# A change to a kernel

A Trainium2 kernel in raw Bass. Each change is traced through the code before it is run; then its result is given, and at the end why.

## The inputs

From the reference program:

~~~python
kernel_name = 'mk_flamingo_gated_d4_seqx_r8_b4f111'
~~~

The reference program's inputs, by name, type and shape:

~~~text
x: float32 [16, 128, 128]
ctx_1024: float32 [16, 128, 128]
mask_BxS2_bk0: bool [16, 128]
mask_Bx1xSxS2_ik1: int32 [16, 1, 128, 128]
mask_Bx1x1xS2_ik0: int32 [16, 1, 1, 128]
g_xattn: float32 [4]
g_ffn: float32 [4]
L0_xattn_ln_x_g: float32 [128]
L0_xattn_ln_x_b: float32 [128]
L0_xattn_ln_l_g: float32 [128]
L0_xattn_ln_l_b: float32 [128]
L0_xattn_q_gamma: float32 [64]
L0_xattn_k_gamma: float32 [64]
L0_xattn_W_q: float32 [128, 128]
L0_xattn_W_kv: float32 [128, 256]
L0_xattn_W_out: float32 [128, 128]
L0_xattn_b_out: float32 [128]
L0_ffn_gate_weight: float32 [16, 128]
L0_ffn_expert_up: float32 [16, 128, 64]
L0_ffn_expert_down: float32 [16, 64, 128]
L0_ffn_shared_up: float32 [128, 256]
L0_ffn_shared_down: float32 [256, 128]
L1_xattn_Wq: float32 [128, 1024]
L1_xattn_Wk: float32 [128, 1024]
L1_xattn_Wv: float32 [128, 1024]
L1_xattn_Wo: float32 [1024, 128]
L1_xattn_bo: float32 [128]
L1_ffn_W_fc: float32 [512, 128]
L1_ffn_b_fc: float32 [512]
L1_ffn_A_fc: float32 [16, 128]
L1_ffn_B_fc: float32 [512, 16]
L1_ffn_W_proj: float32 [128, 512]
L1_ffn_b_proj: float32 [128]
L1_ffn_A_proj: float32 [16, 512]
L1_ffn_B_proj: float32 [128, 16]
L2_xattn_Wq: float32 [128, 128]
L2_xattn_bq: float32 [128]
L2_xattn_Wk: float32 [128, 128]
L2_xattn_bk: float32 [128]
L2_xattn_Wv: float32 [128, 128]
L2_xattn_bv: float32 [128]
L2_xattn_Wo: float32 [128, 128]
L2_xattn_bo: float32 [128]
L2_ffn_gate_w: float32 [8, 128]
L2_ffn_expert_w: float32 [8, 128, 128]
L2_ffn_expert_b: float32 [8, 128]
L2_ffn_combine_w: float32 [128, 128]
L3_xattn_wq: float32 [128, 128]
L3_xattn_bq: float32 [128]
L3_xattn_wk: float32 [128, 128]
L3_xattn_bk: float32 [128]
L3_xattn_wv: float32 [128, 128]
L3_xattn_bv: float32 [128]
L3_xattn_wo: float32 [128, 128]
L3_xattn_bo: float32 [128]
L3_ffn_gate_weight: float32 [32, 128]
L3_ffn_e_score_correction_bias: float32 [32]
L3_ffn_experts_gate_up: float32 [32, 128, 128]
L3_ffn_experts_down: float32 [32, 128, 64]
L3_ffn_shared_gate_w: float32 [128, 128]
L3_ffn_shared_up_w: float32 [128, 128]
L3_ffn_shared_down_w: float32 [128, 128]
~~~

## The kernel

This version passes the check below. Parts that the changes do not touch are left out, as marked.

~~~python
import concourse.bass as bass
from concourse import mybir
from contextlib import ExitStack
F32 = mybir.dt.float32
BF16 = mybir.dt.bfloat16
I32 = mybir.dt.int32
U8 = mybir.dt.uint8
ALU = mybir.AluOpType
ACT = mybir.ActivationFunctionType
AX = mybir.AxisListType
P = 128
NB = 16
T = NB * P
GB = 4
NG = NB // GB
GT = GB * P
LN_EPS = 1e-5
# ... lines 18 to 50 left out
class Kernel:
    def __init__(self, nc, ctx, dram, out):
        self.nc, self.ctx, self.dram, self.out = nc, ctx, dram, out
        self.psum = ctx.enter_context(nc.psum_tensor("psum", [P, 8, 512], F32))
        self.bank = [self.psum[:, i, :] for i in range(8)]
        sb = self.sb
        self.x = sb("x", [P, T])
        self.xnt = sb("xnt", [P, T])
        self.ctx_tok = sb("ctx_tok", [P, T])
        self.ctxt = sb("ctxt", [P, T])
        self.big = [sb(f"big{i}", [P, T]) for i in range(3)]
        self.negb = sb("negb", [P, T])
        self.mask16 = self.negb[:, 0:T // 2].bitcast(BF16)
        self.ident = sb("ident", [P, P])
        self.headmask8 = sb("headmask8", [P, 16])
        self.headmask64 = sb("headmask64", [P, 2])
        self.headmask4 = sb("headmask4", [P, 4])
        self.ones8 = sb("ones8", [P, 4, 32])
        self.ident16 = sb("ident16", [P, P], BF16)
        self.gated_bo = sb("gated_bo", [P, 4, P])
        self.pick = sb("pick", [96, NB, P], BF16)
        self.mask3i = sb("mask3i", [96, P], I32)
        self.mask3f = sb("mask3f", [96, 2, P])
        self.mask3p = sb("mask3p", [96, 2, P], BF16)
        self.cols = sb("cols", [P, NCOL])
        self.rows = sb("rows", [P, NROW])
        self.gate = sb("gate", [P, 8])
        self.gbias = sb("gbias", [P, 8])
        self.minus_half = sb("minus_half", [P, NB])
        self.mv = sb("mv", [P, NB * 2])
        self.bn = sb("bn", [P, 2 * 6])
        self.x_new = sb("x_new", [P, 2, P])
        self.mv_new = sb("mv_new", [P, 2, 2])
        self.rstd = sb("rstd", [P, 5 * NB])
        self.mask0 = sb("mask0", [P, T], U8)
        self.mask2 = sb("mask2", [P, T], I32)
        self.w = {}
        self.sels = sb("sels", [P, 2048], BF16)
        self.combt = sb("combt", [P, T], BF16)
        self.own, self.cleared = [], []
        self.work = sb("work", [P, 13 * 1024])
        self.xn = self.work[:, 0:T]
        self.tail_bias = {0: "b_out0"}
    def sb(self, name, shape, dt=F32):
        return self.ctx.enter_context(self.nc.sbuf_tensor(name, shape, dt))
    def sem(self, name):
        one = self.nc.alloc_semaphore(name)
        self.own.append(one)
        return one
    def stage(self, make, *args, **named):
        self.own = []
        make(self, *args, **named)
        for one in self.own:
            self.nc.gpsimd.sem_clear(one)
        for one in self.cleared:
            self.nc.release_semaphore(one)
        self.cleared = self.own
# ... lines 108 to 130 left out
    def __init__(self, k):
        self.k, self.at = k, 0
    def take(self, words, pattern=None, **sizes):
        a = self.k.work[:, self.at:self.at + words]
        self.at += words
        assert self.at <= 13 * 1024, self.at
        return a.rearrange(pattern, **sizes) if pattern else a
# ... lines 138 to 246 left out
def normalise(k, tag, src, dst, dst_t=None, gain=None, bias=None, stats=False, twice=False, loads=()):
    nc = k.nc
    chain, rooted = k.sem(f"{tag}_chain"), k.sem(f"{tag}_std")
    normed, turned, copied = k.sem(f"{tag}_normed"), k.sem(f"{tag}_turned"), k.sem(f"{tag}_copied")
    mv = k.mv[:, :].rearrange("p (b two) -> p b two", two=2)
    var, std, r, t, r2 = (k.rstd[:, n * NB:(n + 1) * NB] for n in range(5))
    with nc.Block() as block:
# ... lines 254 to 256 left out
        def _(dve):
            done = [0]
            def link(ins):
                done[0] += 1
                ins.then_inc(chain, 1)
                dve.wait_ge(chain, done[0])
            if stats:
                bn = k.work[:, 12 * 1024:12 * 1024 + 6 * NB].rearrange("p (b c) -> p b c", b=NB)
                for b in range(NB):
                    ins = dve.bn_stats(bn[:, b, :], src[:, b * P:(b + 1) * P])
                link(ins)
                for b in range(NB):
                    ins = dve.bn_aggr(mv[:, b, :], bn[:, b, :])
# ... lines 270 to 293 left out
        def _(act):
# ... lines 295 to 299 left out
            if dst_t is not None:
                for g in range(NG):
                    act.wait_ge(turned, g + 1)
                    act.activation(dst_t[:, g * GT:(g + 1) * GT], k.bank[g][:, :], ACT.Identity,
                                   scale=gain if gain is not None else 1.0,
                                   bias=bias if bias is not None else 0.0).then_inc(copied, 1)
# ... lines 306 to 314 left out
def residual(k, dve, sub, b, psum, added, stated, slot, n):
    xb = k.x[:, bass.ds(b * P, P)]
# ... lines 317 to 328 left out
def l0_queries_keys_values(k, lat_t, ctxn_t, qn, kl, kc, v):
    nc, bank = k.nc, k.bank
    a = Arena(k)
    sq = a.take(2 * 3 * P, "p (n c) -> p n c", n=2)
    total, root, inv = (a.take(12, "p (n h) -> p n h", n=2) for _ in range(3))
    normed = a.take(2 * 3 * P, "p (n c) -> p n c", n=2)
    S = {n: k.sem("l0p_" + n) for n in
         ("proj", "sq", "total", "root", "guard", "inv", "scaled", "turn", "copied", "sel")}
# ... lines 337 to 339 left out
    with nc.Block() as block:
# ... lines 341 to 369 left out
        def _(act):
            for n in range(NB + 2):
# ... lines 372 to 385 left out
                if n >= 2:
                    m = n - 2
                    act.wait_ge(S["turn"], m + 1)
                    for part, (dst, gamma) in enumerate(((qn, "q_gamma"), (kl, "k_gamma"),
                                                         (kc, "k_gamma"))):
                        ins = act.activation(dst[:, m * P:(m + 1) * P],
                                             bank[4 + m % 2][:, part * P:(part + 1) * P], ACT.Copy,
                                             scale=k.col(gamma))
# ... lines 394 to 422 left out
def l0_attention(k, qn, kl, kc, v):
    nc, bank, sub = k.nc, k.bank, 0
# ... lines 425 to 431 left out
    on = a.take(P)
    ot = a.take(P)
    yt = a.take(P)
    S = {n: k.sem("l0a_" + n) for n in
         ("qm", "score", "mask", "max", "exp", "turn", "pt", "pv", "inv", "on", "tail1", "ot",
          "proj", "yt", "tail2", "added", "stated")}
    per = 2
# ... lines 439 to 441 left out
    with nc.Block() as block:
# ... lines 443 to 480 left out
        def _(act):
            def step(i, j):
# ... lines 483 to 491 left out
                if at := back(i, j, 3, per, NB // per):
                    n, c = num(*at), at[1]
                    act.wait_ge(S["turn"], n + 1)
                    wait_count(act, S["pv"], n - 1)
                    act.activation(probt[:, c, :], bank[2 + c][:, :], ACT.Copy).then_inc(S["pt"], 1)
                if at := back(i, j, 0, per, NB // per):
                    n, c = num(*at), at[1]
                    wait_count(act, S["score"], n - 1)
                    for h in range(2):
                        act.activation(qm[:, c, h, :], qn[:, bass.ds(n * P, P)], ACT.Copy,
                                       scale=k.headmask64[:, h:h + 1]).then_inc(S["qm"], 1)
# ... lines 503 to 506 left out
        def _(dve):
            def step(i, j):
                if at := back(i, j, 1, per, NB // per):
# ... lines 510 to 512 left out
                    dve.tensor_tensor(s[:, :, 0:P], s[:, :, 0:P],
                                      k.negb[:, bass.ds(n * P, P)].unsqueeze(1).broadcast_to([P, 2, P]),
                                      ALU.add).then_inc(S["mask"], 1)
# ... lines 516 to 518 left out
                if at := back(i, j, 3, per, NB // per):
                    n, c = num(*at), at[1]
                    dve.wait_ge(S["exp"], (n + 1) * 2)
                    dve.reciprocal(rinv[:, c, :], rsum[:, c, :]).then_inc(S["inv"], 1)
                if at := back(i, j, 4, per, NB // per):
                    n, c = num(*at), at[1]
                    dve.wait_ge(S["inv"], n + 1)
                    dve.wait_ge(S["pv"], n + 1)
                    wait_count(dve, S["tail1"], n)
                    dve.tensor_tensor(on.rearrange("p (h c) -> p h c", h=2),
                                      bank[4][:, 0:P].rearrange("p (h c) -> p h c", h=2),
                                      rinv[:, c, :].unsqueeze(2).broadcast_to([P, 2, 64]), ALU.mult)\
                       .then_inc(S["on"], 1)
                tail.dve_add(dve, back(i, j, 7, per, NB // per))
            peeled(dve, NB // per, per, step, 8)
class Tail:
    def __init__(self, k, S, sub, num, on, ot, yt, wo, proj_bank):
        self.k, self.S, self.sub, self.num = k, S, sub, num
        self.on, self.ot, self.yt, self.wo = on, ot, yt, wo
        self.turned, self.proj, self.back = k.bank[5], k.bank[proj_bank], k.bank[7]
    def pe_turn(self, pe, at):
        if at:
            n, S = self.num(*at), self.S
            pe.wait_ge(S["on"], n + 1)
            wait_count(pe, S["ot"], n)
            if self.proj is self.turned:
                wait_count(pe, S["yt"], n)
            pe.transpose(self.turned[:, 0:P], self.on, self.k.ident[:, :]).then_inc(S["tail1"], 1)
    def act_turn(self, act, at):
        if at:
# ... lines 549 to 551 left out
            act.activation(self.ot, self.turned[:, 0:P], ACT.Copy).then_inc(S["ot"], 1)
    def pe_project(self, pe, at):
        if at:
            n, S = self.num(*at), self.S
            pe.wait_ge(S["ot"], n + 1)
# ... lines 557 to 559 left out
    def act_project(self, act, at):
        if at:
# ... lines 562 to 564 left out
            act.activation(self.yt, self.proj[:, 0:P], ACT.Identity, scale=k.gate[:, sub:sub + 1],
                           bias=k.gbias[:, sub:sub + 1]).then_inc(S["yt"], 1)
    def pe_back(self, pe, at):
        if at:
            n, S = self.num(*at), self.S
            pe.wait_ge(S["yt"], n + 1)
            wait_count(pe, S["added"], n)
            pe.transpose(self.back[:, 0:P], self.yt, self.k.ident[:, :]).then_inc(S["tail2"], 1)
    def dve_add(self, dve, at):
        if at:
# ... lines 575 to 580 stand in the diff
    qt = a.take(2 * GT, "p (n c) -> p n c", n=2)
    kt = a.take(2 * GT, "p (n c) -> p n c", n=2)
    vr = a.take(2 * GT, "p (n c) -> p n c", n=2)
# ... lines 584 to 589 left out
    ot = a.take(2 * P, "p (n c) -> p n c", n=2)
    bn = a.take(6)
    wq, wk, wv, wo = (k.w[n] for n in names)
# ... lines 593 to 599 stand in the diff
    def filled(b):
        return 3 + sum(fills(n) is not None for n in range(b))
# ... lines 602 to 604 left out
    with nc.Block() as block:
        @block.tensor
        def _(pe):
            pe.wait_ge(k.late[weights_of], k.late_count[weights_of])
            def project(g, which, out):
                s = slice(g * GT, (g + 1) * GT)
                if which == 0:
                    mm = pe.matmul(out[:, :], wk[:, :], k.ctxt[:, s], start=True, stop=True)
                elif which == 1:
                    mm = pe.matmul(out[:, :], wq[:, :], k.xnt[:, s], start=True, stop=True)
# ... lines 615 to 620 left out
            def score(b):
                c, q = b % 2, qt[:, (b // GB) % 2, (b % GB) * P:(b % GB + 1) * P]
                for half in range(2):
                    if b:
                        pe.wait_ge(S["sub"], 2 * b - 1 + half)
                    for g in (2 * half, 2 * half + 1):
                        lhs, rhs = mask_rows(b)
                        pe.matmul(bank[g][:, :].rearrange("p (i c) -> p i c", i=4), lhs,
                                  rhs.unsqueeze(1).broadcast_to([rhs.shape[0], 4, P]),
                                  start=True, stop=False)
                pe.wait_ge(S["q"], b // GB + 1)
                pe.wait_ge(S["km"], b + 1)
                for g in range(4):
                    r = slice(32 * g, 32 * g + 32)
                    mm = pe.matmul(bank[g][:, :], q[r, :], km[r, c, :, :].rearrange("p i c -> p (i c)"),
                                   start=False, stop=True)
                mm.then_inc(S["score"], 1)
            def turn(b, g):
# ... lines 639 to 644 stand in the diff
                    h = 4 * g + i
                    mm = pe.transpose(bank[4 + g % 2][:, i * P:(i + 1) * P],
                                      prob[:, b % 2, h * P:(h + 1) * P], k.ident[:, :])
                mm.then_inc(S["turn"], 1)
            def gather(b):
                pe.wait_ge(S["vp"], b + 1)
                if b:
                    pe.wait_ge(S["on"], b)
                for g in range(4):
                    pe.wait_ge(S["pt"], 4 * b + g + 1)
                    for i in range(4):
                        r, h = slice(32 * i, 32 * i + 32), 4 * g + i
# ... lines 657 to 664 left out
                mm.then_inc(S["pv"], 1)
            def out(b, fills_before):
                pe.wait_ge(S["on"], b + 1)
                if b:
                    pe.wait_ge(S["added"], b)
# ... lines 670 to 677 left out
            for b in range(NB + 1):
                if b < NB:
                    score(b)
                if b:
                    turn(b - 1, 0)
                    if at := fills(b):
                        if b >= 3:
                            pe.wait_ge(S["added"], b - 2)
                        elif b == 1:
                            pe.wait_ge(S["v"], 1)
                        if at[1] > 0:
                            pe.wait_ge(S["kq"[at[1] - 1]], at[0] + 1)
                        project(*at, bank[7])
                    turn(b - 1, 1)
                    turn(b - 1, 2)
# ... lines 693 to 700 stand in the diff
            pool.memset(vp[:, :, :], 0.0).then_inc(S["zero"], 1)
            for b in range(NB + 1):
                if b < NB:
                    if b % GB == 0:
                        pool.wait_ge(S["k"], b // GB + 1)
                    if b >= 2:
                        pool.wait_ge(S["score"], b - 1)
                    kb = kt[:, (b // GB) % 2, (b % GB) * P:(b % GB + 1) * P]
                    pool.tensor_tensor(km[:, b % 2, :, :], kb.unsqueeze(1).broadcast_to([P, 4, P]),
                                       k.headmask4[:, :].unsqueeze(2).broadcast_to([P, 4, P]),
                                       ALU.mult).then_inc(S["km"], 1)
                if b:
                    m = b - 1
                    if m % GB == 0:
                        pool.wait_ge(S["v"], m // GB + 1)
                    if m == 0:
                        pool.wait_ge(S["zero"], 1)
                    if m >= 2:
                        pool.wait_ge(S["pv"], m - 1)
                    src = vr[:, (m // GB) % 2, (m % GB) * P:(m % GB + 1) * P]
                    pool.tensor_tensor(scatter(vp[:, m % 2, :]),
                                       src.rearrange("p (g i c) -> p g i c", g=4, i=4),
                                       bv.rearrange("p (g i c) -> p g i c", g=4, i=4),
# ... lines 724 to 732 stand in the diff
                if which == 0:
                    act.activation(kt[:, g % 2, :], src[:, :], ACT.Identity, bias=bias_k).then_inc(S["k"], 1)
                elif which == 1:
                    act.activation(qt[:, g % 2, :], src[:, :], ACT.Identity, scale=scale, bias=bias_q)\
                       .then_inc(S["q"], 1)
                else:
                    act.activation(vr[:, g % 2, :], src[:, :], ACT.Copy).then_inc(S["v"], 1)
            for n, src in enumerate((bank[4], bank[5], bank[7])):
# ... lines 741 to 746 stand in the diff
                    act.activation(p, p, ACT.Exp).then_inc(S["exp"], 1)
                for g in range(4):
                    act.wait_ge(S["turn"], 4 * b + g + 1)
                    act.activation(probt[:, g, :], bank[4 + g % 2][:, :], ACT.Copy).then_inc(S["pt"], 1)
# ... lines 751 to 761 stand in the diff
                dve.wait_ge(S["added"], b + 1)
                dve.bn_stats(bn, xb).then_inc(S["stated"], 1)
                dve.wait_ge(S["stated"], 2 * b + 1)
                dve.bn_aggr(k.mv[:, 2 * b:2 * b + 2], bn).then_inc(S["stated"], 1)
            def normalise_of(b):
                dve.wait_ge(S["pv"], b + 1)
                dve.reciprocal(rinv, bank[6][:, P:2 * P]).then_inc(S["inv"], 1)
                dve.wait_ge(S["inv"], b + 1)
# ... lines 770 to 776 stand in the diff
                    s = psum[:, 2 * half:2 * half + 2, :].rearrange("p n (i c) -> p (n i) c", i=4)
                    dve.tensor_reduce(nmax[:, b % 2, 8 * half:8 * half + 8], s, AX.X, ALU.max, negate=True)\
                       .then_inc(S["max"], 1)
                if b >= 2:
                    dve.wait_ge(S["turn"], 4 * (b - 1))
                for half in range(2):
                    s = psum[:, 2 * half:2 * half + 2, :].rearrange("p n (i c) -> p (n i) c", i=4)
                    dve.wait_ge(S["max"], 2 * b + half + 1)
                    dve.tensor_tensor(prob[:, b % 2, half * 1024:(half + 1) * 1024]
                                      .rearrange("p (h c) -> p h c", c=P), s,
                                      nmax[:, b % 2, 8 * half:8 * half + 8].unsqueeze(2)
                                      .broadcast_to([P, 8, P]), ALU.add).then_inc(S["sub"], 1)
# ... lines 789 to 795 left out
def wide_attention(k, tag, out_t, loads):
    nc, bank, psum, sub = k.nc, k.bank, k.psum, 2
# ... lines 798 to 806 left out
    bn = a.take(6)
    ot = k.big[2][:, :].rearrange("p (n c) -> p n c", n=2)
# ... lines 809 to 815 stand in the diff
    def q_src(u):
        return (k.xnt if u < NB else out_t)[:, tokens(u)]
    def k_src(u):
        return (k.ctxt if u < NB else out_t)[:, tokens(u)]
    def v_src(u):
        return (k.ctxt if u < NB else k.xnt)[:, tokens(u)]
    with nc.Block() as block:
        load_into_free(k, block, loads)
        @block.tensor
        def _(pe):
# ... lines 826 to 834 left out
            def score(u, half):
                if u:
                    pe.wait_ge(S["sub"], 2 * u - 1 + half)
                pe.wait_ge(S["kq"], 4 * u + 4)
# ... lines 839 to 844 left out
            def turn(u, half):
                pe.wait_ge(S["norm"], 2 * u + half + 1)
                for t in (2 * half, 2 * half + 1):
                    if t == 0:
                        pe.wait_ge(S["v"], 2 * u + 2)
                    elif t == 1 and u:
                        pe.wait_ge(S["ot"], 2 * u)
                    elif t > 1:
                        pe.wait_ge(S["pt"], 4 * u + t - 1)
                    for n in range(4):
                        c, r = 2 * t + n // 2, n % 2
                        mm = pe.transpose(bank[4 + t % 2][:, n * P:(n + 1) * P],
                                          prob[:, u % 2, 8 * half + 4 * r + c % 4, :], k.ident[:, :])
                    mm.then_inc(S["turn"], 1)
            def gather(u, half):
                out = bank[6 - half]
                pe.wait_ge(S["pt"], 4 * u + 2 * half + 2)
                if half == 0:
                    pe.wait_ge(S["v"], 2 * u + 2)
                    if u:
                        pe.wait_ge(S["read"], u)
                else:
                    pe.wait_ge(S["pt"], 4 * u + 4)
                for c in range(4):
                    t, n = 2 * half + c // 2, 2 * (c % 2)
                    for r in range(2):
# ... lines 871 to 874 left out
                mm.then_inc(S["pv"], 1)
            def project(u):
                pe.wait_ge(S["ot"], 2 * u + 2)
                if u + 1 == U:
                    pe.wait_ge(S["read"], u)
                for c in range(8):
                    one, other = wo[:, c * P:(c + 1) * P], ot[:, u % 2, c * P:(c + 1) * P]
                    if u >= NB:
                        one, other = other, one
                    mm = pe.matmul(bank[6][:, 0:P], one, other, start=(c == 0), stop=(c == 7))
# ... lines 885 to 887 left out
            for u in range(U + 2):
                ahead = u + 1 < U
                if u < U:
                    score(u, 0)
                    score(u, 1)
                if u >= 2:
                    project(u - 2)
                if ahead:
                    if u:
                        pe.wait_ge(S["v"], 2 * u - 1)
                    fill(u + 1, 0, bank[7])
                if 1 <= u <= U:
                    turn(u - 1, 0)
                if ahead:
                    pe.wait_ge(S["kq"], 4 * u + 5)
                    fill(u + 1, 1, bank[7])
                if 1 <= u <= U:
                    turn(u - 1, 1)
                if ahead:
                    pe.wait_ge(S["kq"], 4 * u + 6)
                    fill(u + 1, 2, bank[7])
                if ahead:
# ... lines 910 to 915 stand in the diff
                if u < U:
                    if ahead:
# ... lines 918 to 941 stand in the diff
                act.wait_ge(S["fill"], 4 * u + n + 1)
                at = slice((n % 2) * 512, (n % 2) * 512 + 512)
                if n < 2:
                    act.activation(kt[:, u % 2, at], src[:, :], ACT.Copy).then_inc(S["kq"], 1)
                else:
                    act.activation(qt[:, u % 2, at], src[:, :], ACT.Copy, scale=0.125).then_inc(S["kq"], 1)
# ... lines 948 to 951 left out
            def keep_turned(u, t):
                act.wait_ge(S["turn"], 4 * u + t + 1)
                act.activation(probt[:, t, :], bank[4 + t % 2][:, :], ACT.Copy).then_inc(S["pt"], 1)
            def keep_gathered(u, half):
                act.wait_ge(S["pv"], 2 * u + half + 1)
                act.activation(ot[:, u % 2, half * 512:(half + 1) * 512], bank[6 - half][:, :], ACT.Copy)\
                   .then_inc(S["ot"], 1)
            for n in range(4):
                evict(0, n, bank[4 + n])
            for u in range(U + 1):
# ... lines 962 to 967 stand in the diff
                    keep_turned(u - 1, 0)
                    keep_turned(u - 1, 1)
                if ahead:
                    evict(u + 1, 1, bank[7])
# ... lines 972 to 974 left out
                if ahead:
                    evict(u + 1, 2, bank[7])
                if u < U:
# ... lines 978 to 983 stand in the diff
                if u < U:
                    for j, src in enumerate((bank[7], bank[4])):
# ... lines 986 to 991 stand in the diff
                dve.wait_ge(S["score"], 2 * u + half + 1)
                s = psum[:, 2 * half:2 * half + 2, :].rearrange("p n (i c) -> p (n i) c", i=4)
                h = slice(8 * half, 8 * half + 8)
                dve.tensor_reduce(nmax[:, u % 2, h], s, AX.X, ALU.max, negate=True).then_inc(S["max"], 1)
                if u >= 2:
                    dve.wait_ge(S["turn"], 4 * (u - 2) + 2 * half + 2)
                dve.wait_ge(S["max"], 2 * u + half + 1)
                dve.tensor_tensor(prob[:, u % 2, h, :], s,
                                  nmax[:, u % 2, h].unsqueeze(2).broadcast_to([P, 8, P]), ALU.add)\
                   .then_inc(S["sub"], 1)
            def total(u, half):
                h = slice(8 * half, 8 * half + 8)
                dve.wait_ge(S["exp"], 2 * u + half + 1)
                dve.tensor_reduce(rsum[:, u % 2, h], prob[:, u % 2, h, :], AX.X, ALU.add).then_inc(S["sum"], 1)
                dve.wait_ge(S["sum"], 2 * u + half + 1)
                dve.reciprocal(rinv[:, u % 2, h], rsum[:, u % 2, h]).then_inc(S["inv"], 1)
            def finish(u):
                b = u % NB
                dve.wait_ge(S["out"], u + 1)
                if u < NB:
                    dve.scalar_tensor_tensor(out=out_t[:, tokens(u)], in0=bank[6][:, 0:P], scalar=k.col("bo1"),
                                             in1=k.xnt[:, tokens(u)], op0=ALU.add, op1=ALU.add)\
# ... lines 1014 to 1026 stand in the diff
                    maximum(u, 1)
                if u >= 2:
                    finish(u - 2)
                if u < U:
# ... lines 1031 to 1047 left out
class Route:
    NONE, MARK = -3e38, 3e38
    def __init__(self, k, a, tag, E, groups, top_groups, top, kind, gate_w, rbias=None, factor=1.0):
        self.k, self.E, self.G, self.top_groups, self.top = k, E, groups, top_groups, top
        self.kind, self.gate_w, self.rbias, self.factor = kind, gate_w, rbias, factor
        def take(n, words=NB):
            return a.take(words * n, "p (t e) -> p t e", t=words)
        self.st = a.take(GT)
        self.s, self.w, self.low = take(E), take(E), take(E)
        self.base = take(E) if rbias is not None else self.s
        self.v = take(E + 8 - top)
        self.rep = take(E + 8 - top)
        if groups:
            spare = 8 - top_groups if groups >= 8 else 0
            self.gsc, self.grep = take(groups + spare), take(groups + spare)
            self.gmask = take(groups)
            self.tmp = [take(groups) for _ in range(4)]
        self.tot, self.best = a.take(NB), take(8)
        self.parts = a.take((3 * NB * E + 1) // 2).bitcast(BF16).rearrange("p (t q e) -> p t q e", t=NB, q=3)
        self.S = {n: k.sem(f"{tag}_" + n) for n in
                  ("logit", "st", "turn", "chain", "shift", "exp", "parts", "turn2", "comb")}
    def logits(self, pe):
        k, S = self.k, self.S
# ... lines 1071 to 1074 left out
    def turn(self, pe):
        k, S = self.k, self.S
        pe.wait_ge(S["st"], 1)
        for c in range(GB):
            mm = pe.transpose(k.bank[5][:, c * P:(c + 1) * P], self.st[:, c * P:(c + 1) * P], k.ident[:, :])
        mm.then_inc(S["turn"], 1)
    def turn_back(self, pe, g):
        k, S, rows = self.k, self.S, 3 * self.E
# ... lines 1083 to 1091 left out
        k, S = self.k, self.S
# ... lines 1093 to 1098 left out
    def keep(self, act, g):
        k, S, rows = self.k, self.S, 3 * self.E
        act.wait_ge(S["turn2"], g + 1)
        act.activation(k.combt[0:rows, g * GT:(g + 1) * GT], k.bank[7][0:rows, :], ACT.Copy)\
           .then_inc(S["comb"], 1)
    def choose(self, dve):
        k, S, E, G, best = self.k, self.S, self.E, self.G, self.best
# ... lines 1106 to 1108 left out
        def link(ins):
            done[0] += 1
            ins.then_inc(S["chain"], 1)
            dve.wait_ge(S["chain"], done[0])
        def wide(x, n):
            return x.unsqueeze(2).broadcast_to([P, NB, n])
        def mark(marked, val, n, count):
            for b in range(NB):
                ins = dve.max(best[:, b, :], val[:, b, 0:n])
# ... lines 1118 to 1120 left out
            for b in range(NB):
                ins = dve.match_replace(marked[:, b, :], best[:, b, :], val[:, b, :], self.MARK)
            link(ins)
        def ranked(val, out, count, cmp, rank):
            for e in range(G):
                ins = dve.memset(rank[:, :, e:e + 1], float(G - 1 - e))
# ... lines 1127 to 1138 left out
        for c in range(GB):
            ins = dve.tensor_copy(s[:, c::GB, :], k.bank[5][:, c * P:(c + 1) * P]
# ... lines 1141 to 1153 left out
        else:
# ... lines 1155 to 1174 left out
            for b in range(0, NB, 4):
                ins = dve.tensor_tensor(v[:, b:b + 4, 0:E].rearrange("p t (g s) -> p t g s", s=gs),
# ... lines 1177 to 1191 left out
def feed_forward(k, tag, sub, tiles, function, ahead, lags, one_down=False, routing=None, spare=(), bias=None,
                 requantise=None, joint=False):
    nc, bank = k.nc, k.bank
# ... lines 1195 to 1208 left out
    if not last_sub:
        xn = a.take(2 * GT, "p (n c) -> p n c", n=2)
        bn, mv = a.take(6 * GB, "p (b c) -> p b c", b=GB), a.take(2 * NB, "p (b c) -> p b c", b=NB)
        var, rstd, t = a.take(NB), a.take(NB), a.take(NB)
# ... lines 1213 to 1216 left out
    S = {n: k.sem(f"{tag}_" + n) for n in
         ("up", "up2", "act", "second", "prod", "sel", "made", "summed", "down", "comb", "biased", "added",
          "stated", "aggr", "chain", "rstd", "normed", "turned", "kept", "stored")}
# ... lines 1220 to 1228 left out
    turned = bank[7] if second or routed else bank[3]
# ... lines 1230 to 1245 left out
    with nc.Block() as block:
        @block.tensor
        def _(pe):
# ... lines 1249 to 1297 left out
            def turn(g):
                pe.wait_ge(S["normed"], g + 1)
                if g:
                    pe.wait_ge(S["kept"], g)
                for b in range(GB):
                    mm = pe.transpose(turned[:, b * P:(b + 1) * P], xn[:, g % 2, b * P:(b + 1) * P],
                                      k.ident[:, :])
                mm.then_inc(S["turned"], 1)
# ... lines 1306 to 1328 left out
        def _(act):
            def activate(n):
# ... lines 1331 to 1333 left out
                act.activation(ring[n % R], bank[n % 2][:, :], function,
                               bias=tiles[j][1] if tiles[j][1] is not None else 0.0).then_inc(S["act"], 1)
# ... lines 1336 to 1355 left out
        def _(dve):
# ... lines 1357 to 1368 left out
            def add(g):
                xg = k.x[:, g * GT:(g + 1) * GT]
# ... lines 1371 to 1375 left out
            def statistics(g):
                dve.wait_ge(S["added"], g + 1)
                for b in range(GB):
                    ins = dve.bn_stats(bn[:, b, :], k.x[:, (g * GB + b) * P:(g * GB + b + 1) * P])
                ins.then_inc(S["stated"], 1)
                dve.wait_ge(S["stated"], g + 1)
                for b in range(GB):
                    ins = dve.bn_aggr(mv[:, g * GB + b, :], bn[:, b, :])
                ins.then_inc(S["aggr"], 1)
            def normalise_group(g):
# ... lines 1386 to 1388 left out
                for b in range(GB):
                    dst = xn[:, g % 2, b * P:(b + 1) * P]
                    ins = dve.tensor_scalar(dst, k.x[:, (g * GB + b) * P:(g * GB + b + 1) * P],
# ... lines 1392 to 1408 left out
        def _(pool):
# ... lines 1410 to 1426 left out
            def reciprocal_root(n):
                g0, g1 = roots[n]
                done = [5 * n]
                of = slice(g0 * GB, g1 * GB)
                def link(ins):
                    done[0] += 1
                    ins.then_inc(S["chain"], 1)
                    pool.wait_ge(S["chain"], done[0])
# ... lines 1435 to 1440 left out
                pool.tensor_tensor(rstd[:, of], rstd[:, of], t[:, of], ALU.mult).then_inc(S["rstd"], g1 - g0)
            if bias is not None:
                xv = k.x[:, :].rearrange("p (b c) -> p b c", b=NB)
# ... lines 1444 to 1462 left out
class Requantise:
    def __init__(self, k, a, bank):
        self.k, self.bank = k, bank
        self.peak, self.allpeak, self.per_step, self.step_size, self.spread = (a.take(2) for _ in range(5))
        self.ones, self.turned_max = a.take(P), a.take(2)[0:2, 0:1]
        self.q = a.take(512)
        self.chain, self.peaked, self.reduced, self.lora = (
            k.sem("l1w_" + n) for n in ("chain", "peak", "reduced", "lora"))
        self.weights = (k.w["wfc"], k.w["wproj"])
        self.done = 0
    def link(self, dve, ins):
        self.done += 1
        ins.then_inc(self.chain, 1)
        dve.wait_ge(self.chain, self.done)
    def vector(self, dve, m):
        k, bank, q, step_size, per_step = self.k, self.bank, self.q, self.step_size, self.per_step
# ... lines 1479 to 1512 left out
    def tensor(self, pe, m):
        k, bank = self.k, self.bank
        if m == 6:
            pe.wait_ge(self.peaked, 2)
            pe.transpose(bank[0:2, 0:P], self.peak, k.ident[:, :]).then_inc(self.reduced, 1)
# ... lines 1518 to 1521 left out
        elif m == 13:
            pe.wait_ge(self.chain, 2)
            pe.matmul(bank[:, :], k.w["afc"][:, :], k.w["bfct"][:, :], start=True, stop=True).then_inc(self.lora, 1)
        elif m == 19:
            pe.wait_ge(self.chain, 10)
# ... lines 1527 to 1530 left out
def build(nc, dram, out, stages=8):
    ctx = ExitStack()
    with ctx:
# ... lines 1534 to 1540 left out
        k.stage(normalise, "n_ctx", k.ctx_tok, k.ctx_tok, ctxn, k.col("ln_x_g"), k.col("ln_x_b"), stats=True)
        k.stage(normalise, "n_lat", k.x, k.xn, lat, k.col("ln_l_g"), k.col("ln_l_b"), stats=True,
                twice=True)
        qn, kl, kc = k.big[0], k.big[1], k.ctx_tok
        k.stage(l0_queries_keys_values, lat, ctxn, qn, kl, kc, v0)
        k.stage(l0_attention, qn, kl, kc, v0)
        if stages > 1:
            k.stage(normalise, "n1", k.x, k.xn, k.xnt)
# ... lines 1549 to 1551 left out
            k.stage(feed_forward, "f0", 1, tiles, ACT.Silu, ahead=20, lags=(1, 3, 4), requantise=Requantise, spare=(k.ctx_tok, *k.big),
                    routing=dict(E=16, groups=4, top_groups=2, top=4, kind="sigmoid", gate_w=w["gate0"],
                                 factor=2.5))
        g3u3 = [(w["g3"], dram["g3"]), (w["u3"], dram["u3"])]
# ... lines 1556 to 1562 stand in the diff
        if stages > 4:
            k.stage(small_head_attention, "a2", 4, ("wq2", "wk2", "wv2", "wo2"), k.col("bq2"), k.col("bk2"),
# ... lines 1565 to 1571 stand in the diff
                    spare=(k.big[0], k.big[2], k.negb),
                    routing=dict(E=8, groups=None, top_groups=None, top=2, kind="softmax", gate_w=w["gate2"]))
        if stages > 6:
            k.stage(small_head_attention, "a3", 6, ("wq3", "wk3", "wv3", "wo3"), k.col("bq3"), k.col("bk3"),
# ... lines 1576 to 1582 stand in the diff
            k.stage(feed_forward, "f3", 7, tiles, ACT.Silu, ahead=16, lags=(0, 0, 0),
                    spare=(k.big[0], k.big[2], k.negb, k.ctxt),
                    routing=dict(E=32, groups=8, top_groups=4, top=6, kind="sigmoid", gate_w=w["gate3"],
# ... lines 1586 to 1645 left out
def kernel(**inputs):
# ... lines 1647 to 1651 left out
    dram = {n[3:]: nc.dram_tensor(n, v.shape, mybir.dt.from_np(v.dtype), kind="ExternalInput").ap()
# ... lines 1653 to 1658 left out
~~~

## The check

Each version is built for the chip and then run in the instruction-level simulator with its race detector on. The run must end, and the outputs must be finite and agree with the reference within bounds. A version can fail by a data race, a semaphore race, a deadlock, NaN or inf, wrong values, a read of memory that it has not written, or a refusal by the build. The simulator fills memory that was never written with NaN and refuses most reads of bytes that still belong to an earlier tile.

## Change 1, to the kernel above

~~~diff
--- before.py
+++ after.py
@@ -575,6 +575,52 @@
             n, S = self.num(*at), self.S
             dve.wait_ge(S["tail2"], n + 1)
             residual(self.k, dve, self.sub, n, self.back[:, 0:P], S["added"], S["stated"], 0, n)
+class NormalisedTail:
+    def __init__(self, k, a, S, out, per):
+        self.k, self.S, self.out, self.per = k, S, out, per
+        self.xn = a.take(2 * P * per, "p (n c) -> p n c", n=2)
+        self.mv = k.mv[:, :].rearrange("p (b two) -> p b two", two=2)
+        self.var, self.r, self.t, self.nr, self.nm = (k.rstd[:, n * NB:(n + 1) * NB] for n in range(5))
+        self.links = 0
+    def link(self, pool, ins):
+        self.links += 1
+        ins.then_inc(self.S["chain"], 1)
+        pool.wait_ge(self.S["chain"], self.links)
+    def root(self, pool, n):
+        S, of = self.S, slice(n * self.per, (n + 1) * self.per)
+        var, r, t, nr, nm = (one[:, of] for one in (self.var, self.r, self.t, self.nr, self.nm))
+        pool.wait_ge(S["stated"], 2 * (n + 1) * self.per)
+        self.link(pool, pool.tensor_scalar(var, self.mv[:, of, 1], LN_EPS, None, ALU.add))
+        self.link(pool, pool.tensor_tensor(r, var, self.k.minus_half[:, of], ALU.pow))
+        self.link(pool, pool.tensor_tensor(t, r, r, ALU.mult))
+        self.link(pool, pool.tensor_tensor(t, t, var, ALU.mult))
+        self.link(pool, pool.tensor_scalar(t, t, 0.5, -1.5, ALU.mult, ALU.add))
+        self.link(pool, pool.tensor_tensor(nr, r, t, ALU.mult))
+        pool.tensor_scalar(r, nr, -1.0, None, ALU.mult)
+        pool.tensor_tensor(nm, self.mv[:, of, 0], nr, ALU.mult).then_inc(S["root"], 1)
+    def scale(self, act, n):
+        S = self.S
+        act.wait_ge(S["root"], n + 1)
+        if n >= 2:
+            act.wait_ge(S["turned"], n - 1)
+        for i in range(self.per):
+            b = n * self.per + i
+            ins = act.activation(self.xn[:, n % 2, i * P:(i + 1) * P], self.k.x[:, b * P:(b + 1) * P], ACT.Identity,
+                                 scale=self.r[:, b:b + 1], bias=self.nm[:, b:b + 1])
+        ins.then_inc(S["normed"], 1)
+    def turn(self, pe, n):
+        S = self.S
+        pe.wait_ge(S["normed"], n + 1)
+        if n:
+            pe.wait_ge(S["kept"], n)
+        for i in range(self.per):
+            mm = pe.transpose(self.out[:, i * P:(i + 1) * P], self.xn[:, n % 2, i * P:(i + 1) * P],
+                              self.k.ident[:, :])
+        mm.then_inc(S["turned"], 1)
+    def keep(self, act, n):
+        S, w = self.S, self.per * P
+        act.wait_ge(S["turned"], n + 1)
+        act.activation(self.k.xnt[:, n * w:(n + 1) * w], self.out[:, 0:w], ACT.Copy).then_inc(S["kept"], 1)
 def small_head_attention(k, tag, sub, names, bias_q, bias_k, bv, bo, mask_rows, set_mask, weights_of, selectors):
     nc, bank, psum = k.nc, k.bank, k.psum
     a = Arena(k)
@@ -593,7 +639,8 @@
     scale = 8.0 ** -0.5
     S = {n: k.sem(f"{tag}_" + n) for n in
          ("setup", "stepped", "zero", "proj", "k", "q", "v", "km", "vp", "score", "max", "sub", "exp", "turn", "pt", "pv",
-          "inv", "on", "out", "added", "stated", "xb", "sel")}
+          "inv", "on", "out", "added", "stated", "xb", "sel", "chain", "root", "normed", "turned", "kept")}
+    after = NormalisedTail(k, a, S, bank[4], 2)
     def fills(b):
         g, r = divmod(b, GB)
         return (g + 1, r - 1) if 1 <= r <= 3 and g + 1 < NG else None
@@ -639,6 +686,8 @@
                 n = 4 * b + g
                 if g % 2 == 0:
                     pe.wait_ge(S["exp"], 2 * b + g // 2 + 1)
+                if g == 0 and b >= 6 and b % 2 == 0:
+                    pe.wait_ge(S["kept"], (b - 6) // 2 + 1)
                 if n >= 2:
                     pe.wait_ge(S["pt"], n - 1)
                 for i in range(4):
@@ -693,8 +742,13 @@
                     if b >= 2:
                         out(b - 2, filled(b + 1))
                     turn(b - 1, 3)
+                    if b >= 6 and b % 2 == 0:
+                        pe.wait_ge(S["pt"], 4 * b - 1)
+                        after.turn(pe, (b - 6) // 2)
                     gather(b - 1)
+            after.turn(pe, NB // 2 - 2)
             out(NB - 1, filled(NB))
+            after.turn(pe, NB // 2 - 1)
         @block.gpsimd
         def _(pool):
             xv = k.x[:, :].rearrange("p (b c) -> p b c", b=NB)
@@ -724,9 +778,13 @@
                                        ALU.add).then_inc(S["vp"], 1)
                 if b >= 5 and (b - 5) % 2 == 0 and b < 13:
                     selector_piece(pool, k, *selectors, S["sel"], (b - 5) // 2)
-                if b == 0:
-                    pool.tensor_tensor(xv, xv, bo.unsqueeze(1).broadcast_to([P, NB, P]), ALU.add)\
+                if b < NG:
+                    xg = xv[:, b * GB:(b + 1) * GB, :]
+                    pool.tensor_tensor(xg, xg, bo.unsqueeze(1).broadcast_to([P, GB, P]), ALU.add)\
                         .then_inc(S["xb"], 1)
+                if b >= 4 and b % 2 == 0:
+                    after.root(pool, (b - 4) // 2)
+            after.root(pool, NB // 2 - 1)
         @block.scalar
         def _(act):
             def evict(g, which, src):
@@ -741,6 +799,8 @@
                 act.wait_ge(S["proj"], n + 1)
                 evict(0, n, src)
             for b in range(NB):
+                if b >= 5 and b % 2 == 1:
+                    after.scale(act, (b - 5) // 2)
                 for half in range(2):
                     act.wait_ge(S["sub"], 2 * b + half + 1)
                     p = prob[:, b % 2, half * 1024:(half + 1) * 1024]
@@ -751,11 +811,18 @@
                     if g == 0 and (at := fills(b + 1)):
                         act.wait_ge(S["proj"], filled(b + 1) + 1)
                         evict(*at, bank[7])
+                    if g == 3 and b >= 5 and b % 2 == 1:
+                        after.keep(act, (b - 5) // 2)
+            for n in (NB // 2 - 2, NB // 2 - 1):
+                after.scale(act, n)
+                after.keep(act, n)
         @block.vector
         def _(dve):
             gate = k.gate[:, sub:sub + 1]
             def residual_of(b):
                 xb = k.x[:, b * P:(b + 1) * P]
+                if b % GB == 0:
+                    dve.wait_ge(S["xb"], b // GB + 1)
                 dve.wait_ge(S["out"], b + 1)
                 dve.scalar_tensor_tensor(out=xb, in0=bank[7][:, 0:P], scalar=gate, in1=xb, op0=ALU.mult,
                                          op1=ALU.add).then_inc(S["added"], 1)
@@ -770,7 +837,6 @@
                 dve.tensor_tensor(ot[:, b % 2, :], bank[6][:, 0:P], rinv, ALU.mult).then_inc(S["on"], 1)
             dve.wait_ge(k.late[weights_of], k.late_count[weights_of])
             set_mask(dve, S["stepped"], S["setup"])
-            dve.wait_ge(S["xb"], 1)
             for b in range(NB):
                 dve.wait_ge(S["score"], b + 1)
                 for half in range(2):
@@ -809,7 +875,8 @@
     wq, wk, wv, wo = (k.w[n] for n in ("wq1", "wk1", "wv1", "wo1"))
     S = {n: k.sem(f"{tag}_" + n) for n in
          ("xb", "fill", "fillv", "kq", "v", "score", "max", "sub", "exp", "sum", "inv", "norm", "turn",
-          "pt", "pv", "ot", "out", "read", "stated")}
+          "pt", "pv", "ot", "out", "read", "stated", "chain", "root", "normed", "turned", "kept")}
+    after = NormalisedTail(k, a, S, bank[7], 1)
     U = 2 * NB
     def tokens(u):
         return slice((u % NB) * P, (u % NB + 1) * P)
@@ -910,6 +977,12 @@
                     if u:
                         pe.wait_ge(S["pt"], 4 * u - 1)
                     fill(u + 1, 3, bank[4])
+                if u >= NB + 4:
+                    if ahead:
+                        pe.wait_ge(S["kq"], 4 * u + 7)
+                    else:
+                        pe.wait_ge(S["v"], min(2 * u - 1, 2 * U))
+                    after.turn(pe, u - NB - 4)
                 if 1 <= u <= U:
                     gather(u - 1, 0)
                     gather(u - 1, 1)
@@ -918,24 +991,35 @@
                         pe.wait_ge(S["kq"], 4 * u + 7)
                     else:
                         pe.wait_ge(S["v"], 2 * u - 1)
+                    if u >= NB + 4:
+                        pe.wait_ge(S["kept"], u - NB - 3)
                     fill_values(u, 0, bank[7])
                     if ahead:
                         pe.wait_ge(S["kq"], 4 * u + 8)
                     else:
                         pe.wait_ge(S["pt"], 4 * u - 1)
                     fill_values(u, 1, bank[4])
+            for b in (NB - 2, NB - 1):
+                after.turn(pe, b)
         @block.gpsimd
         def _(pool):
             xv = k.x[:, :].rearrange("p (b c) -> p b c", b=NB)
-            pool.tensor_tensor(xv, xv, k.gated_bo[:, 2, :].unsqueeze(1).broadcast_to([P, NB, P]), ALU.add)\
-                .then_inc(S["xb"], 1)
-            for u in range(U):
+            for u in range(U + 2):
+                if u >= U:
+                    after.root(pool, u - NB - 2)
+                    continue
                 for half in range(2):
                     pool.wait_ge(S["inv"], 2 * u + half + 1)
                     h = slice(8 * half, 8 * half + 8)
                     pool.tensor_tensor(prob[:, u % 2, h, :], prob[:, u % 2, h, :],
                                        rinv[:, u % 2, h].unsqueeze(2).broadcast_to([P, 8, P]), ALU.mult)\
                         .then_inc(S["norm"], 1)
+                if 4 <= u < 4 + NG:
+                    xg = xv[:, (u - 4) * GB:(u - 3) * GB, :]
+                    pool.tensor_tensor(xg, xg, k.gated_bo[:, 2, :].unsqueeze(1).broadcast_to([P, GB, P]), ALU.add)\
+                        .then_inc(S["xb"], 1)
+                if u >= NB + 2:
+                    after.root(pool, u - NB - 2)
         @block.scalar
         def _(act):
             def evict(u, n, src):
@@ -962,6 +1046,8 @@
                 ahead, behind = u + 1 < U, u >= 1
                 if u < U:
                     exponential(u, 0)
+                if u >= NB + 3:
+                    after.scale(act, u - NB - 3)
                 if ahead:
                     evict(u + 1, 0, bank[7])
                 if behind:
@@ -978,6 +1064,8 @@
                     exponential(u, 1)
                 if ahead:
                     evict(u + 1, 3, bank[4])
+                if u >= NB + 4:
+                    after.keep(act, u - NB - 4)
                 if behind:
                     keep_gathered(u - 1, 0)
                     keep_gathered(u - 1, 1)
@@ -986,6 +1074,10 @@
                         act.wait_ge(S["fillv"], 2 * u + j + 1)
                         act.activation(v[:, u % 2, j * 512:(j + 1) * 512], src[:, :], ACT.Copy)\
                            .then_inc(S["v"], 1)
+            after.keep(act, NB - 3)
+            for b in (NB - 2, NB - 1):
+                after.scale(act, b)
+                after.keep(act, b)
         @block.vector
         def _(dve):
             def maximum(u, half):
@@ -1014,13 +1106,14 @@
                        .then_inc(S["read"], 1)
                     return
                 xb = k.x[:, tokens(u)]
+                if b % GB == 0:
+                    dve.wait_ge(S["xb"], b // GB + 1)
                 dve.scalar_tensor_tensor(out=xb, in0=bank[6][:, 0:P], scalar=k.gate[:, sub:sub + 1], in1=xb,
                                          op0=ALU.mult, op1=ALU.add).then_inc(S["read"], 1)
                 dve.wait_ge(S["read"], u + 1)
                 dve.bn_stats(bn, xb).then_inc(S["stated"], 1)
                 dve.wait_ge(S["stated"], 2 * b + 1)
                 dve.bn_aggr(k.mv[:, 2 * b:2 * b + 2], bn).then_inc(S["stated"], 1)
-            dve.wait_ge(S["xb"], 1)
             for u in range(U + 2):
                 if u < U:
                     maximum(u, 0)
@@ -1556,7 +1649,6 @@
         if stages > 2:
             k.stage(wide_attention, "ab1", k.big[0], g3u3)
         if stages > 3:
-            k.stage(normalise, "n3", k.x, k.xn, k.xnt)
             tiles = [(cut("wfc", j), k.cols[:, C_BFC + j:C_BFC + j + 1], None, None, cut("wproj", j))
                      for j in range(4)]
             k.stage(feed_forward, "f1", 3, tiles, ACT.Gelu, ahead=2, lags=(1, 3, 4), bias=k.gated_bo[:, 3, :])
@@ -1565,7 +1657,6 @@
                     k.rows[:, R_BV2:R_BV2 + P], k.gated_bo[:, 0, :], k.full_mask_rows, k.set_full_mask, 2,
                     (8, 128))
         if stages > 5:
-            k.stage(normalise, "n5", k.x, k.xn, k.xnt)
             tiles = [(cut("ew2", j), k.cols[:, C_EB + j:C_EB + j + 1], None,
                       k.sels[:, j * P:(j + 1) * P], w["comb2"][:, :]) for j in range(8)]
             k.stage(feed_forward, "f2", 5, tiles, ACT.Silu, ahead=16, lags=(1, 4, 5), joint=True, one_down=True,
@@ -1576,7 +1667,6 @@
                     k.rows[:, R_BV3:R_BV3 + P], k.gated_bo[:, 1, :], k.key_mask_rows, k.set_key_mask, 3,
                     (32, 64))
         if stages > 7:
-            k.stage(normalise, "n7", k.x, k.xn, k.xnt)
             tiles = [(cut("g3", j), None, cut("u3", j), k.sels[:, j * P:(j + 1) * P], cut("down3", j))
                      for j in range(16)]
             tiles += [(w["sg3"][:, :], None, w["su3"][:, :], None, w["sd3"][:, :])]
~~~

### Trace

1. The diff, hunk by hunk.
- `NormalisedTail` is new: arena buffer `xn` (2 slots), views of `k.mv` and `k.rstd`, and `root` on gpsimd, `scale`/`keep` on scalar, `turn` on tensor.
- `small_head_attention`: five more semaphores; `after` with `bank[4]`, per=2; a `kept` wait in `turn`; `after.turn` calls; x biased in four pieces; `root`, `scale`, `keep` calls; the `xb` wait moves into `residual_of`.
- `wide_attention`: the same with `bank[7]`, per=1; the x bias moves to trips 4..7.
- `build`: the `normalise` stages n3, n5 and n7 go.

2. Arithmetic of `root`. `var` = variance + eps, `r` = var^-0.5, `t` = 0.5·r²·var − 1.5, and `nr` = r·t = −rstd. Then `r` = −nr = rstd and `nm` = mean·nr = −mean·rstd. `scale` gives x·rstd − mean·rstd, the wanted normalisation, with [P,1] fp32 scale and bias. Six links per call raise `chain` cumulatively, matching `self.links`. The write of `r` has no increment of its own; `nm` after it does. Could `root` be raised before `r` has landed? Each Pool core takes its instructions in order, and the Trainium skill (GPSIMD engine) says completion needs all eight cores. So `nm` complete implies `r` is past on every core. `nm` reads `nr`, which the sixth link has waited for.

3. Operands and space. Gpsimd touches only SBUF; PE transposes fp32 into PSUM; ACT reads PSUM. The wide stage adds 256 words and the small one 512. Visible small pieces: qt, kt, vr 3072, ot 256, bn 6; by their indexing prob is 4096, probt 2048, km 1024. That is 10502, plus 512 = 11014, leaving about 2300 words of 13312 for vp, rinv and nmax. The takes in 584–589 are unseen, so the total is not formed exactly.

4. Small head, bank 4. On PE trip b=6: `turn(5,2)` writes bank 4, `turn(5,3)` writes bank 5, then the wait `pt >= 23`. ACT raises pt to 4·5+2+1 = 23 on copying g=2 of block 5, so bank 4 is free. `after.turn(0)` writes columns 0..255. The next writer of bank 4 is `turn(6,0)` on trip 7, with b=6 even: it waits `kept >= 1`. `keep(0)` runs on ACT trip 5 after g=3. PE trip 16: `after.turn(5)` waits pt 63, block 15 g=2. After the loop, turn(6) waits kept 6 and turn(7) waits kept 7. Every reuse has its wait.

5. Small head, progress. ACT trip 2n+5 opens with `scale(n)`, needing root n+1. Pool does `root(n)` at the end of trip 2n+4, needing stated 4(n+1): residuals of blocks 0..2n+1. Where does DVE issue residual 2n+1? Lines 789–795 are left out. PE bounds it: `out(b-2)` on trip b waits `added >= b-2`, so residual b−3 must be possible while PE is on trip b. Residual 2n+1 is thus due by trip 2n+4, when only score(2n+4) is out. That needs km(2n+4), and gather(2n+3) needs vp(2n+3); Pool issues both on trip 2n+4 before `root(n)`. Neither needs ACT trip 2n+5. For n=0: Pool trip 4, ACT trip 5, PE trip 6. No cycle appears.

6. Small head, tail. ACT's loop covers scale/keep 0..5 (trips 5,7..15), then 6 and 7. Pool covers roots 0..6 (trips 4..16), then 7. PE covers turns 0..5, then 6, `out(15)`, 7. turn(6) needs root(6): stated 28, blocks to 13; out(13) was on trip 15. turn(7) needs stated 32, after `out(15)`. ACT does keep(6) before scale(7), and PE's turn(6) precedes `out(15)`. Counts agree.

7. `xn` slots: `scale(n)`, n>=2, waits turned n−1, which turn(n−2) sets. Was xnt still wanted as a q source when `keep(n)` writes it? `fills` projects group g+1 on trips 4g+1..4g+3, the last being trip 11 for group 3. `keep(0)` writes tokens 0..255 at ACT trip 5, group 0 being read at the start. keep(6), the first in group 3, comes after the loop. ACT itself waited for those projections to evict them, so the order is carried.

8. The split `xb`. Pool trips 0..3 add groups 0..3. `residual_of(b)` at b=0,4,8,12 waits xb 1..4; DVE order covers the other blocks. The removed whole-x wait guarded only these x accesses in the printed code.

9. Wide, bank 7. On PE trip u=20, `kq >= 87` is 4·21+3: fill 2 of unit 21 has been copied out of bank 7. `after.turn(0)` writes, and before `fill_values(20,0,bank[7])` PE waits `kept >= 1`. Later `fill(u+1,0,bank[7])` waits v 2u−1. Trip 31: v 61 means fill_values(30,0) is out, and its own fill_values waits kept 12 = keep(11). Trip 32: v 63 is unit 31, j=0. Trip 33: min(65,64)=64, the most v reaches. Without the `min` it could not be met; with it the wait is reachable.

10. Wide, progress. DVE `finish(16+n)` is on trip n+18; Pool `root(n)` ends trip n+18; ACT `scale(n)` is on trip n+19; PE turn(n) and ACT keep(n) are on trip n+20. ACT trip u places `keep(u-20)` after evict(u+1,3) and before `keep_gathered`; PE places its turn after fill 3 and before gather, the same order. ACT scale waits turned n−1, set on PE trip n+18. The ends: Pool trips 32, 33 give roots 14, 15; ACT's loop gives scales 0..13 and keeps 0..12, then keep 13 and 14, 15; PE gives turns 0..13, then 14, 15. All sixteen match, and no wait precedes its producer.

11. Wide, does `keep` overwrite xnt too soon? `v_src(u)` for u>=16 is xnt. Block b is read by PE on trip 16+b and evicted by ACT that trip, while keep(b) is on ACT trip 20+b. `finish(u)` for u<16 reads xnt on DVE by trip 17; `stated` from the same DVE queue comes later. Both readers are done, and so are PE's reads through `q_src`, which takes xnt only for u<16 and whose fills ACT has evicted by trip 14. The x bias on trips 4..7 precedes finish(16), which waits xb 1; xb 2..4 follow at 20, 24 and 28.

12. Removed stages. n3, n5 and n7 read k.x and filled xnt from `mv`; the tails fill all 2048 columns (8×256, 16×128) in the same layout. Semaphore growth is five per attention stage, small against the 256 on the core that the Trainium skill (Architecture) gives, of which some are reserved.

13. Weighing. No printed line shows an unordered reuse or a wait that cannot be met. The riskiest access is `after.turn` on bank 4 between softmax transposes, closed by `pe.wait_ge(S["pt"], 4 * b - 1)` and the `kept` wait in `turn`. Doubt remains over left-out DVE placement and arena takes. A pass is forecast.

Verdict before the run: it passes the check (chance of passing: 88 in 100).

### Result

The version passed the check. It also gave the right result on a Trainium2 chip.

## Why change 1 passed

A near version failed with a data race:

~~~text
PsumBankConflict: PSUM bank conflict (core 0): DVE READ(psum) and the earlier PE WRITE(psum) both use PSUM bank 6, partitions 0-31, and nothing orders them: the earlier instruction is PE instruction #2136 and engine DVE is only synchronized with PE instructions through #2135.
Prior Instruction I-5089 :  PE Matmult wait:S[ab1_normed]>=1 out=[dt.float32@psum_set+3200:[[4096, 128], [1, 128]]] in=[dt.float32@ident_set:[[128, 128], [1, 128]], dt.float32@work_set+12390:[[13312, 128], [1, 128]]] start_tensor_calc=True stop_tensor_calc=True is_transpose=True tile_size=(128, 128) tile_position=(0, 0)  update:S[ab1_turned]++1
[cut]
~~~

From that version to this one (the hunks that bear on the fault; 6 others are left out):

~~~diff
--- before.py
+++ after.py
@@ -874,5 +877,5 @@
          ("xb", "fill", "fillv", "kq", "v", "score", "max", "sub", "exp", "sum", "inv", "norm", "turn",
           "pt", "pv", "ot", "out", "read", "stated", "chain", "root", "normed", "turned", "kept")}
-    after = NormalisedTail(k, a, S, bank[6][:, P:], 1)
+    after = NormalisedTail(k, a, S, bank[7], 1)
     U = 2 * NB
     def tokens(u):
@@ -959,6 +960,4 @@
                 if u >= 2:
                     project(u - 2)
-                if u >= NB + 4:
-                    after.turn(pe, u - NB - 4)
                 if ahead:
                     if u:
@@ -979,4 +978,10 @@
                         pe.wait_ge(S["pt"], 4 * u - 1)
                     fill(u + 1, 3, bank[4])
+                if u >= NB + 4:
+                    if ahead:
+                        pe.wait_ge(S["kq"], 4 * u + 7)
+                    else:
+                        pe.wait_ge(S["v"], min(2 * u - 1, 2 * U))
+                    after.turn(pe, u - NB - 4)
                 if 1 <= u <= U:
                     gather(u - 1, 0)
@@ -987,4 +992,6 @@
                     else:
                         pe.wait_ge(S["v"], 2 * u - 1)
+                    if u >= NB + 4:
+                        pe.wait_ge(S["kept"], u - NB - 3)
                     fill_values(u, 0, bank[7])
                     if ahead:
~~~

The most breakable point is where the new transposes land in PSUM, since a bank must not be touched by two engines at once. That rule is the Trainium skill's (PSUM) and the message's own.

In the near version the wide stage used `bank[6][:, P:]`, and `after.turn` directly followed `project(u - 2)`. The message's `psum_set+3200` is 6·512+128, bank 6 column 128, and `S[ab1_normed]>=1` makes it turn 0, trip 20. The DVE read is likely `finish(18)` reading `bank[6][:, 0:P]`. It waits only for `out`, so DVE was ordered through #2135, likely the last matmul of `project(18)`, and not through the transpose #2136. Disjoint columns do not help.

Here `after = NormalisedTail(k, a, S, bank[7], 1)` removes DVE from the pair: the printed DVE reads in that stage use banks 0 to 3 and 6. Bank 7 is shared by PE and ACT only. `pe.wait_ge(S["kq"], 4 * u + 7)` admits the transpose after fill 2 has been copied out, and `pe.wait_ge(S["kept"], u - NB - 3)` holds `fill_values(u, 0, bank[7])` until it has been read. By the same skill page the near version would probably collide on a chip (not run).

The trace in hindsight. The forecast was right. Step 9 decided it: on trip 20, `kq` 87 is 4·21+3, fill 2 of unit 21, and `kept` 1 guards the next write of bank 7.

Step 5 is false in "when only score(2n+4) is out": on trip 4 `fills(4)` is None, so turns 0 to 2 of block 3 are issued before `out(2)` waits `added` 2. Those turns need ACT trip 3, so its no-cycle result stands.

No step asked which banks DVE reads, the property that the near run turned on; step 13 ranked bank 4 first instead.

Steps 3, 5 and 12 rested partly on left-out lines: arena takes, the DVE loop's end, the body of `normalise`. The result settles that space sufficed and nothing deadlocked.

To carry over. When new PE output is placed in spare columns of a PSUM bank, list every engine that touches that bank, at any column, and check that each is ordered against the new write in both directions.
